# A change to a kernel

A Trainium2 kernel in raw Bass. Each change is traced through the code before it is run; then its result is given, and at the end why.

## The inputs

From the reference program:

~~~python
kernel_name = 'mk_vit_tower_d1_tok_img512_r4_93eed6'
~~~

The reference program's inputs, by name, type and shape:

~~~text
x: float32 [16, 3, 96, 96]
L0_tok_w: float32 [128, 768]
L0_tok_b: float32 [128]
L0_attn_w_q_u: float32 [128, 512]
L0_attn_w_k_u: float32 [128, 512]
L0_attn_w_v_u: float32 [128, 512]
L0_attn_w_q_c: float32 [128, 512]
L0_attn_w_k_c: float32 [128, 512]
L0_attn_w_v_c: float32 [128, 512]
L0_attn_w_out: float32 [512, 128]
L0_ffn_Wg: float32 [128, 8]
L0_ffn_W1: float32 [8, 128, 512]
L0_ffn_b1: float32 [8, 512]
L0_ffn_W2: float32 [8, 512, 128]
L0_ffn_b2: float32 [8, 128]
~~~

## The kernel

This version passes the check below. Parts that the changes do not touch are left out, as marked.

~~~python
from contextlib import ExitStack
import concourse.bass as bass
from concourse import mybir
P = 128
F32 = mybir.dt.float32
F32R = mybir.dt.float32r
ALU = mybir.AluOpType
ACT = mybir.ActivationFunctionType
AX_X = mybir.AxisListType.X
EPS = 1e-5
NEG = -1e30
QU, KU, VU, QC, KC, VC = range(6)
def vit_layer(nc, patches, tok_w, consts, small, w_qkv, w_out, w1, w2, out, dims):
    B, S, D, HEADS, DH, E, DFF, KP = (dims[k] for k in ("B", "S", "D", "HEADS", "DH", "E", "DFF", "KP"))
    T = B * S
    HT = T // 2
    CH = HEADS * DH // P
    CF = DFF // P
    NB = 4
    NG = B // NB
    GT = NB * S
    ROWS = P
    BLK = CH * (NB // 2)
    WIDE = BLK * S
    TT = 96
    NT = T // TT
    NCH = E * CF
    SCALE = float(DH) ** -0.5
    assert D == P and DH == 64 and S <= 64 and WIDE <= 512 and HT <= 512 and NT * TT == T and CF == 4
    with ExitStack() as ctx:
        def sb(name, shape, dt=F32):
            return ctx.enter_context(nc.sbuf_tensor(name, shape, dt))
        def sem(name):
            return ctx.enter_context(nc.semaphore(name))
        ps = ctx.enter_context(nc.psum_tensor("ps", [P, 8, 512], F32))
        patch_sb = sb("patch_sb", [P, KP, T])
        tok_w_sb = sb("tok_w_sb", [P, KP, D])
        const_sb = sb("const_sb", [P, 2 * P + 3 * S])
        small_sb = sb("small_sb", [P, 1 + 2 * E + E * CF])
# ... lines 40 to 45 left out
        w_qkv_sb = sb("w_qkv_sb", [P, 6, CH * P])
        w_qkv_hi = sb("w_qkv_hi", [P, 6, CH * P], F32R)
        w_qkv_lo = sb("w_qkv_lo", [P, 6, CH * P], F32R)
# ... lines 49 to 63 left out
        x_hi = sb("x_hi", [P, B, 64], F32R)
        x_lo = sb("x_lo", [P, B, 64], F32R)
# ... lines 66 to 92 left out
        def halves(tile, slots, start=0):
            flat = tile[:].rearrange("p a b -> p (a b)")[:, start:start + slots * T]
            return flat.rearrange("p (s h t) -> p s h t", s=slots, h=2)
        ga, gb = halves(patch_sb, 4), halves(patch_sb, 2, 4 * T)
        zb, hid = halves(w_qkv_sb, 2), halves(w_qkv_sb, 2, 2 * T)
        def split_parts(tile):
            w = tile[:].rearrange("p a b -> p (a b)")[:, T:T + 4 * P]
            return halves(tile, 1)[:, 0], w.rearrange("p (s n) -> p s n", s=2)
        xs_hi, w1_hi = split_parts(w_qkv_hi)
        xs_lo, w1_lo = split_parts(w_qkv_lo)
        w2_ring = sb("w2_ring", [P, 2, 2 * P])
        b2_sum = sb("b2_sum", [P, 1])
        b2_twice = sb("b2_twice", [P, 1])
        y = xs
        tokw_in, const_in, small_in = sem("tokw_in"), sem("const_in"), sem("small_in")
        patch_in = [sem(f"patch_in{k}") for k in range(KP)]
        qkv_in = [sem(f"qkv_in{k}") for k in range(6)]
        wout_in, w1_in, w2_in = sem("wout_in"), sem("w1_in"), sem("w2_in")
        stored = sem("stored")
        psum_clear, fills, masks_ready, xpads_ready = sem("psum_clear"), sem("fills"), sem("masks_ready"), sem("xpads_ready")
        qkv_hi_ready, qkv_split = sem("qkv_hi_ready"), sem("qkv_split")
        emb_done, res_ready = sem("emb_done"), sem("res_ready")
        cen_done, xc_ready, sq_ready, var_done, sd_ready, rstd_ready, ndiag_ready, norm_mm, xn_ready = (
            sem("cen_done"), sem("xc_ready"), sem("sq_ready"), sem("var_done"), sem("sd_ready"), sem("rstd_ready"),
            sem("ndiag_ready"), sem("norm_mm"), sem("xn_ready"))
        xhi_ready, x_split = sem("xhi_ready"), sem("x_split")
        part_done = sem("part_done")
        part_taken = [sem(f"part_taken{b}") for b in range(4)]
        look_done, sc_done, gate_done, su_done = sem("look_done"), sem("sc_done"), sem("gate_done"), sem("su_done")
        lookt_ready, look_ready, scm_ready, gate_ready = (
            sem("lookt_ready"), sem("look_ready"), sem("scm_ready"), sem("gate_ready"))
        sut_ready, su_ready, logit_ready, max_ready, shift_ready, exp_ready, sum_ready, inv_ready, prob_ready = (
            sem("sut_ready"), sem("su_ready"), sem("logit_ready"), sem("max_ready"), sem("shift_ready"),
            sem("exp_ready"), sem("sum_ready"), sem("inv_ready"), sem("prob_ready"))
        pt_done, pt_ready, pv_done, o_ready = sem("pt_done"), sem("pt_ready"), sem("pv_done"), sem("o_ready")
        proj_done = sem("proj_done")
        route_mm, route_step, route_exp, diag_ready, share_mm = (
            sem("route_mm"), sem("route_step"), sem("route_exp"), sem("diag_ready"), sem("share_mm"))
        xs_ready, xshi_ready, xs_split, ratio_ready = sem("xs_ready"), sem("xshi_ready"), sem("xs_split"), sem("ratio_ready")
        w1hi_ready, w1_split, w2_ready = sem("w1hi_ready"), sem("w1_split"), sem("w2_ready")
        up_done, down_done, zb_ready, ga_ready, gb_ready, hid_ready = (
            sem("up_done"), sem("down_done"), sem("zb_ready"), sem("ga_ready"), sem("gb_ready"),
            sem("hid_ready"))
        b2s_ready, b2_ready, y_ready = sem("b2s_ready"), sem("b2_ready"), sem("y_ready")
        ROUTE_STEPS = 12
        def pair(b, n):
            return ps[:, b:b + 2, 0:n]
        emb_ps = pair(0, HT)
        gate_ps, look_ps, sc_ps = pair(2, WIDE), pair(4, WIDE), pair(6, WIDE)
        su_ps, pt_ps, o_ps = gate_ps, look_ps, sc_ps
        attn_ps = pair(0, HT)
        HN = NT // 2
        def norm_banks(k, half):
            b = (2 + half, 4 + half, 6 + half) if k == 0 else (half, half, half)
            return ps[:, b[0], 0:HT], ps[0:TT, b[1], 0:HN], ps[:, b[2], 0:HT]
        def route_ps(half):
            return ps[0:TT, half, 0:HN * E].rearrange("p (n e) -> p n e", n=HN)
        down_ps, up_ps = pair(0, HT), (pair(2, HT), pair(4, HT))
        NQK = 5 * CH
        EARLY = 3 * CH
        def part_qk(h, k):
            return h * NQK + k + (2 if h == 1 and k >= EARLY else 0)
        def part_v(pair):
            return NQK + EARLY + pair if pair < 2 else 2 * NQK + pair
        def bank(part):
            if part > part_v(4):
                return 1
            return part % 4 if part < NQK else part % 2
        def by_vector(part):
            return part < NQK and part % 2 == 1
        def taken(eng, part):
            before = sum(bank(k) == bank(part) for k in range(part))
            eng.wait_ge(part_taken[bank(part)], before + 1)
        def bank_before(part):
            return max((k for k in range(part) if bank(k) == bank(part)), default=None)
        def split_mm(pe, dst, w, w_lo, x, x_lo, first=True, last=True):
            pe.matmul(dst, w, x, start=first, stop=False)
            pe.matmul(dst, w_lo, x, start=False, stop=False)
            return pe.matmul(dst, w, x_lo, start=False, stop=last)
        block = ctx.enter_context(nc.Block())
        @block.tensor
        def _(pe):
            def center(k, half):
                pe.wait_ge(res_ready, 2 * k + half + 1)
                pe.matmul(norm_banks(k, half)[0], centering, (h0, h1)[k][:, half], start=True, stop=True)\
                    .then_inc(cen_done, 1)
            def variance(k, half):
                pe.wait_ge(sq_ready, 2 * k + half + 1)
                for n in range(HN):
                    mm = pe.matmul(norm_banks(k, half)[1][:, n:n + 1], sq[:, half, n * TT:(n + 1) * TT],
                                   mean_w[:, 0:1], start=True, stop=True)
                mm.then_inc(var_done, 1)
            def spread_deviation(k, half):
                pe.wait_ge(ndiag_ready, 2 * k + half + 1)
                spread(norm_banks(k, half)[2], 0, half).then_inc(norm_mm, 1)
            def spread(dst, k, half):
                tiles = slice(half * HN, (half + 1) * HN)
                return pe.matmul(dst, ones[0:TT, :], diag[0:TT, k, tiles].rearrange("p n t -> p (n t)"),
                                 start=True, stop=True)
            pe.wait_ge(tokw_in, 16)
            for k in range(KP):
                pe.wait_ge(patch_in[k], 16)
                for half in range(2):
                    mm = pe.matmul(emb_ps[:, half], tok_w_sb[:, k], patch_sb[:, k, half * HT:(half + 1) * HT],
                                   start=(k == 0), stop=(k == KP - 1))
                    if k == KP - 1:
                        mm.then_inc(emb_done, 1)
            pe.wait_ge(psum_clear, 2)
            pe.wait_ge(const_in, 16)
            for half in range(2):
                center(0, half)
            pe.wait_ge(fills, 2)
            for half in range(2):
                variance(0, half)
            for half in range(2):
                spread_deviation(0, half)
            def project_qk(h, first, last):
                pe.wait_ge(x_split, h + 1)
                for k in range(first, last):
                    m, c = divmod(k, CH)
                    part = part_qk(h, k)
                    if h == 0 and c == 0:
                        pe.wait_ge(qkv_split, m + 1)
                    if bank_before(part) is not None:
                        taken(pe, bank_before(part))
                    ch, two = slice(c * P, (c + 1) * P), slice(h * B // 2, (h + 1) * B // 2)
                    split_mm(pe, ps[:, bank(part), 0:HT], w_qkv_hi[:, m, ch], w_qkv_lo[:, m, ch],
                             x_hi[:, two, 0:S], x_lo[:, two, 0:S]).then_inc(part_done, 1)
            def project_v(pair):
                part = part_v(pair)
                pe.wait_ge(qkv_split, 6)
                taken(pe, bank_before(part))
                two = slice(2 * pair, 2 * pair + 2)
                split_mm(pe, ps[:, bank(part), :], x_hi[:, two].rearrange("p b s -> p (b s)"),
                         x_lo[:, two].rearrange("p b s -> p (b s)"),
                         w_qkv_hi[:, VC], w_qkv_lo[:, VC]).then_inc(part_done, 1)
            def by_head(g, dst, a, b):
                for blk in range(BLK):
                    c, q = divmod(blk, NB // 2)
                    for hp in range(2):
                        for bp in range(2):
                            at = g * GT + (2 * q + bp) * S
                            rows = slice(64 * hp, 64 * hp + 64)
                            mm = pe.matmul(dst[64 * bp:64 * bp + S, hp, blk * S:(blk + 1) * S],
                                           qk[rows, a, c, at:at + S], qk[rows, b, c, at:at + S], start=True, stop=True)
                return mm
            def projected(g, *projections):
                for m in projections:
                    for c in range(CH):
                        taken(pe, part_qk(g // 2, m * CH + c))
            def look_scores(g):
                projected(g, QU, KU)
                if g == 1:
                    pe.wait_ge(lookt_ready, 1)
                if g >= 2:
                    pe.wait_ge(pt_ready, 2 * (g - 1))
                by_head(g, look_ps, KU, QU).then_inc(look_done, 1)
            def gate_scores(g):
                projected(g, VU, QC)
                if g == 0:
                    projected(g, KC)
                else:
                    pe.wait_ge(su_ready, g)
                by_head(g, gate_ps, VU, QC).then_inc(gate_done, 1)
            def causal_scores(g):
                projected(g, QC, KC)
                if g == 1:
                    pe.wait_ge(scm_ready, 1)
                if g >= 2:
                    pe.wait_ge(o_ready, 2 * (g - 1))
                by_head(g, sc_ps, QC, KC).then_inc(sc_done, 1)
            def gate_sums(g):
                pe.wait_ge(look_ready, g + 1)
                pe.wait_ge(gate_ready, g + 1)
                for hp in range(2):
                    for blk in range(BLK):
                        for bp in range(2):
                            rows, cols = slice(64 * bp, 64 * bp + 64), slice(blk * S, (blk + 1) * S)
                            mm = pe.matmul(su_ps[64 * bp:64 * bp + S, hp, cols], gate[rows, hp, cols],
                                           look[rows, hp, cols], start=True, stop=True)
                mm.then_inc(su_done, 1)
            def transpose_probs(g):
                if g < NG - 1:
                    pe.wait_ge(lookt_ready, g + 2)
                else:
                    pe.wait_ge(pt_ready, 2 * g)
                pe.wait_ge(prob_ready, g + 1)
                for hp in range(2):
                    for blk in range(BLK):
                        for bp in range(2):
                            rows, cols = slice(64 * bp, 64 * bp + 64), slice(blk * S, (blk + 1) * S)
                            mm = pe.matmul(pt_ps[64 * bp:64 * bp + S, hp, cols], soft[rows, g % 2, hp, cols],
                                           ident[rows, 64 * bp:64 * bp + S], start=True, stop=True)
                    mm.then_inc(pt_done, 1)
            def weighted_values(g):
                if g < NG - 1:
                    pe.wait_ge(scm_ready, g + 2)
                else:
                    pe.wait_ge(o_ready, 2 * g)
                for q in range(2):
                    taken(pe, part_v(2 * g + q))
                for hp in range(2):
                    pe.wait_ge(pt_ready, 2 * g + hp + 1)
                    for blk in range(BLK):
                        c, q = divmod(blk, NB // 2)
                        head = slice((2 * c + hp) * 64, (2 * c + hp + 1) * 64)
                        mm = pe.matmul(o_ps[64 * hp:64 * hp + 64, q, c * 2 * S:(c + 1) * 2 * S],
                                       v_sb[:, 2 * g + q, head], prob_t[:, hp, blk], start=True, stop=True)
                mm.then_inc(pv_done, 1)
            def project_out(g):
                half = g // 2
                cols = slice(g % 2 * GT, (g % 2 + 1) * GT)
                pe.wait_ge(o_ready, 2 * (g + 1))
                pe.wait_ge(wout_in, 16)
                taken(pe, part_v(B // 4) if half == 0 else part_v(B // 2 - 1))
                for c in range(CH):
                    mm = pe.matmul(attn_ps[:, half, cols], w_out_sb[:, c], o_t[:, c, g * GT:(g + 1) * GT],
                                   start=(c == 0), stop=(c == CH - 1))
                mm.then_inc(proj_done, 1)
            def route(half):
                pe.wait_ge(xn_ready, 3 + half)
                for n in range(HN):
                    at = half * HT + n * TT
                    mm = pe.matmul(route_ps(half)[:, n], xn2[:, at:at + TT], w_gate, start=True, stop=True)
                mm.then_inc(route_mm, 1)
            def spread_share(half):
                pe.wait_ge(diag_ready, 2 * half + 1)
                spread(ps[:, half, 0:HT], 0, half).then_inc(share_mm, 1)
            def spread_ratio(half):
                pe.wait_ge(diag_ready, 2 * half + 2)
                pe.wait_ge(xs_ready, half + 1)
                spread(ps[:, half, 0:HT], 1, half).then_inc(share_mm, 1)
            project_qk(0, 0, NQK)
            look_scores(0)
            project_qk(1, 0, 1)
            gate_scores(0)
            project_qk(1, 1, 2)
            causal_scores(0)
            project_qk(1, 2, 4)
            gate_sums(0)
            project_qk(1, 4, 5)
            look_scores(1)
            project_qk(1, 5, 6)
            gate_scores(1)
            project_qk(1, 6, 7)
            causal_scores(1)
            project_qk(1, 7, 9)
            gate_sums(1)
            project_qk(1, 9, 12)
# ... lines 342 to 362 left out
            project_v(5)
            variance(1, 0)
            causal_scores(3)
            project_v(6)
            gate_sums(3)
            transpose_probs(2)
            spread_deviation(1, 0)
            weighted_values(2)
            project_v(7)
            route(0)
            project_out(2)
            transpose_probs(3)
            weighted_values(3)
            spread_share(0)
            spread_ratio(0)
            project_out(3)
            center(1, 1)
            variance(1, 1)
            spread_deviation(1, 1)
            route(1)
            spread_share(1)
            spread_ratio(1)
            def up(e, c):
                n = e * CF + c
                slot, at = c // 2, slice((c % 2) * P, (c % 2 + 1) * P)
                pe.wait_ge(w1_split, 2 * e + slot + 1)
                if not (isinstance(n, int) and n < 2):
                    pe.wait_ge(zb_ready, n - 1)
                for half in range(2):
                    mm = split_mm(pe, up_ps[c % 2][:, half], w1_hi[:, slot, at], w1_lo[:, slot, at],
                                  xs_hi[:, half], xs_lo[:, half])
                mm.then_inc(up_done, 1)
            def down(e, c):
                n = e * CF + c
                slot, at = c // 2, slice((c % 2) * P, (c % 2 + 1) * P)
                first, last = isinstance(n, int) and n == 0, isinstance(n, int) and n == NCH - 1
                pe.wait_ge(w2_ready, 2 * e + slot + 1)
                pe.wait_ge(hid_ready, n + 1)
                for half in range(2):
                    mm = pe.matmul(down_ps[:, half], w2_ring[:, slot, at], hid[:, c % 2, half], start=first, stop=last)
                mm.then_inc(down_done, 1)
            pe.wait_ge(xs_split, 2)
            for c in range(CF):
# ... lines 406 to 414 left out
            for c in range(CF):
                down(E - 1, c)
        @block.scalar
        def _(act):
            nc.scalar.preload_act_table(ACT.Sqrt)
            act.wait_ge(small_in, 16)
            for half in range(2):
                act.wait_ge(emb_done, half + 1)
                nc.scalar.activation(h0[:, half], emb_ps[:, half], ACT.Identity, bias=tok_b).then_inc(res_ready, 1)
            def take_centered(k, half):
                act.wait_ge(cen_done, 2 * k + half + 1)
                nc.scalar.copy(xc[:, half], norm_banks(k, half)[0]).then_inc(xc_ready, 1)
            def deviation(k, half):
                act.wait_ge(var_done, 2 * k + half + 1)
                nc.scalar.activation(sd[0:TT, half * HN:(half + 1) * HN], norm_banks(k, half)[1], ACT.Sqrt,
                                     bias=eps[0:TT]).then_inc(sd_ready, 1)
            for half in range(2):
                take_centered(0, half)
            act.wait_ge(fills, 3)
            for half in range(2):
                deviation(0, half)
            nc.scalar.preload_act_table(ACT.Tanh)
            def take_qk(h, first, last):
                for k in range(first, last):
                    m, c = divmod(k, CH)
                    part = part_qk(h, k)
                    if by_vector(part):
                        continue
                    act.wait_ge(part_done, part + 1)
                    nc.scalar.copy(qk[:, m, c, h * HT:(h + 1) * HT], ps[:, bank(part), 0:HT])\
                        .then_inc(part_taken[bank(part)], 1)
            def take_v(pair):
                act.wait_ge(part_done, part_v(pair) + 1)
                nc.scalar.copy(v_sb[:, pair], ps[:, bank(part_v(pair)), :]).then_inc(part_taken[bank(part_v(pair))], 1)
            def lookahead(g):
                act.wait_ge(look_done, g + 1)
                if g >= 1:
                    act.wait_ge(su_done, g)
                nc.scalar.activation(look[0:ROWS], look_ps[0:ROWS], ACT.Tanh, scale=SCALE / 2)\
                    .then_inc(lookt_ready, 1)
            def gate_tanh(g):
                act.wait_ge(su_done, g + 1)
                if g >= 2:
                    act.wait_ge(pt_done, 2 * (g - 1))
                nc.scalar.activation(soft[0:ROWS, g % 2], su_ps[0:ROWS], ACT.Tanh, scale=0.5).then_inc(sut_ready, 1)
            def exponent(g):
                act.wait_ge(shift_ready, g + 1)
                nc.scalar.activation(soft[0:ROWS, g % 2], soft[0:ROWS, g % 2], ACT.Exp, scale=SCALE).then_inc(exp_ready, 1)
            def take_probs(g):
                for hp in range(2):
                    act.wait_ge(pt_done, 2 * g + hp + 1)
                    if g == 0:
                        act.wait_ge(fills, 4)
                    if g >= 1:
                        act.wait_ge(pv_done, g)
                    for bp in range(2):
                        rows = slice(64 * bp, 64 * bp + S)
                        ins = nc.scalar.copy(prob_t[rows, hp, :, bp], pt_ps[rows, hp].rearrange("p (n s) -> p n s", s=S))
                    ins.then_inc(pt_ready, 1)
            def take_o(g):
                act.wait_ge(pv_done, g + 1)
                for q in range(2):
                    at = o_t[:].rearrange("p c (g q w) -> p c g q w", g=NG, q=2)
                    nc.scalar.copy(at[:, :, g, q], o_ps[:, q].rearrange("p (c w) -> p c w", c=CH)).then_inc(o_ready, 1)
            def route_exponent(half):
                act.wait_ge(route_step, half * ROUTE_STEPS + 2)
                tiles = slice(half * HN, (half + 1) * HN)
                nc.scalar.activation(g_exp[0:TT, tiles], g_shift[0:TT, tiles], ACT.Exp).then_inc(route_exp, 1)
            def take_ratio(half):
                act.wait_ge(share_mm, 2 * half + 2)
                nc.scalar.copy(ratio[:, half], ps[:, half, 0:HT]).then_inc(ratio_ready, 1)
            take_qk(0, 0, NQK)
            lookahead(0)
            take_qk(1, 0, 4)
            gate_tanh(0)
            take_qk(1, 4, 5)
            lookahead(1)
            take_qk(1, 5, 7)
            exponent(0)
            take_qk(1, 7, 9)
            gate_tanh(1)
            take_qk(1, 9, 12)
            take_probs(0)
            take_v(0)
            take_v(1)
            take_qk(1, 12, 14)
            exponent(1)
            take_o(0)
# ... lines 503 to 515 left out
            take_v(5)
            deviation(1, 0)
            nc.scalar.preload_act_table(ACT.Tanh)
            take_v(6)
            gate_tanh(3)
            take_probs(2)
            take_o(2)
            take_v(7)
            exponent(3)
            route_exponent(0)
            nc.scalar.preload_act_table(ACT.Sqrt)
            take_probs(3)
            take_o(3)
            take_ratio(0)
            take_centered(1, 1)
            deviation(1, 1)
            nc.scalar.preload_act_table(ACT.Exp)
            route_exponent(1)
            nc.scalar.preload_act_table(ACT.Gelu)
            take_ratio(1)
            def gelu_first(n, c):
                s = c % 2
                act.wait_ge(up_done, n + 1)
                if not (isinstance(n, int) and n < 4):
                    act.wait_ge(hid_ready, n - 3)
                act.nop(nofuse=True)
                nc.scalar.activation(ga[:, c], up_ps[s], ACT.Gelu, bias=b1_sb[:, bass.ds(n, 1)]).then_inc(ga_ready, 1)
            def gelu_second(n, s):
                act.wait_ge(zb_ready, n + 1)
                if not (isinstance(n, int) and n < 2):
                    act.wait_ge(hid_ready, n - 1)
                act.nop(nofuse=True)
                nc.scalar.activation(gb[:, s], zb[:, s], ACT.Gelu, bias=b1_sb[:, bass.ds(n, 1)]).then_inc(gb_ready, 1)
            def step(n, c):
                s = c % 2
                gelu_first(n, c)
                if not (isinstance(n, int) and n < 1):
                    gelu_second(n - 1, 1 - s)
            for c in range(CF):
                step(c, c)
            with act.Fori(1, E) as e:
                for c in range(CF):
                    step(e * CF + c, c)
            gelu_second(NCH - 1, 1)
        @block.vector
        def _(dve):
            nc.vector.memset(mean_w[:], 1.0 / D).then_inc(fills, 1)
            nc.vector.memset(ones[:], 1.0).then_inc(fills, 1)
            nc.vector.memset(eps[:], EPS).then_inc(fills, 1)
            nc.vector.memset(x_hi[:, :, S:].bitcast(F32), 0.0).then_inc(xpads_ready, 1)
            nc.vector.memset(x_lo[:, :, S:].bitcast(F32), 0.0).then_inc(xpads_ready, 1)
            for above in (32, 96):
                nc.vector.memset(ps[above:above + 32, 2:8, 0:WIDE], 0.0).then_inc(psum_clear, 1)
            nc.vector.memset(prob_t[:], 0.0).then_inc(fills, 1)
            dve.wait_ge(const_in, 16)
            nc.vector.tensor_copy(
                masks[:], const_sb[:, 2 * P:].rearrange("p (k o s) -> p k o s", k=3, o=1).broadcast_to([P, 3, BLK, S]))\
                .then_inc(masks_ready, 1)
            dve.wait_ge(small_in, 16)
            nc.vector.reduce_sum(b2_sum[:], b2_sb, AX_X).then_inc(b2s_ready, 1)
            dve.wait_ge(b2s_ready, 1)
            nc.vector.tensor_scalar(b2_twice[:], b2_sum[:], 2.0, None, ALU.mult).then_inc(b2_ready, 1)
            def square(k, half):
                dve.wait_ge(xc_ready, 2 * k + half + 1)
                nc.vector.tensor_tensor(sq[:, half], xc[:, half], xc[:, half], ALU.mult).then_inc(sq_ready, 1)
            def deviation(k, half):
                tiles = slice(half * HN, (half + 1) * HN)
                dve.wait_ge(sd_ready, 2 * k + half + 1)
                nc.vector.reciprocal(rstd[0:TT, tiles], sd[0:TT, tiles]).then_inc(rstd_ready, 1)
                dve.wait_ge(rstd_ready, 2 * k + half + 1)
                spread_out(0, rstd, half).then_inc(ndiag_ready, 1)
            def normed(k, half):
                dve.wait_ge(norm_mm, 2 * k + half + 1)
                nc.vector.tensor_tensor((xn, xn2)[k][:, half * HT:(half + 1) * HT], xc[:, half],
                                        norm_banks(k, half)[2], ALU.mult).then_inc(xn_ready, 1)
            def spread_out(k, by_token, half):
                tiles, n = slice(half * HN, (half + 1) * HN), HN
                return nc.vector.tensor_tensor(
                    diag[0:TT, k, tiles],
                    ident[0:TT, 0:TT].rearrange("p (o t) -> p o t", o=1).broadcast_to([TT, n, TT]),
                    by_token[0:TT, tiles].rearrange("p (n o) -> p n o", o=1).broadcast_to([TT, n, TT]), ALU.mult)
            def split_x(h):
                images = slice(h * B // 2, (h + 1) * B // 2)
                x = xn[:, h * HT:(h + 1) * HT].rearrange("p (b s) -> p b s", s=S)
                dve.wait_ge(xn_ready, h + 1)
                nc.vector.tensor_copy(x_hi[:, images, 0:S], x).then_inc(xhi_ready, 1)
                dve.wait_ge(xhi_ready, h + 1)
                nc.vector.tensor_tensor(x_lo[:, images, 0:S], x, x_hi[:, images, 0:S].bitcast(F32), ALU.subtract)\
                    .then_inc(x_split, 1)
            for half in range(2):
                square(0, half)
            for half in range(2):
                deviation(0, half)
            for half in range(2):
                normed(0, half)
                split_x(half)
            def take_qk():
                for part in filter(by_vector, range(NQK)):
                    m, c = divmod(part, CH)
                    dve.wait_ge(part_done, part + 1)
                    nc.vector.tensor_copy(qk[:, m, c, 0:HT], ps[:, bank(part), 0:HT])\
                        .then_inc(part_taken[bank(part)], 1)
            def over(mask):
                return mask.rearrange("p (o w) -> p o w", o=1).broadcast_to([ROWS, 2, WIDE])
            def wide(rows):
                return rows[0:ROWS].rearrange("p (n o) -> p n o", o=1).broadcast_to([ROWS, 2 * BLK, S])
            def soft_blocks(g):
                return soft[0:ROWS, g % 2].rearrange("p h (n s) -> p (h n) s", s=S)
            def mask_look(g):
                dve.wait_ge(lookt_ready, g + 1)
                nc.vector.scalar_tensor_tensor(look[0:ROWS], look[0:ROWS], 1.0, over(look_mask), ALU.add, ALU.mult)\
                    .then_inc(look_ready, 1)
            def mask_scores(g):
                dve.wait_ge(sc_done, g + 1)
                if g >= 1:
                    dve.wait_ge(logit_ready, g)
                nc.vector.tensor_tensor(sc_m[0:ROWS], sc_ps[0:ROWS], over(causal_mask), ALU.add)\
                    .then_inc(scm_ready, 1)
            def mask_gate(g):
                dve.wait_ge(gate_done, g + 1)
                if g >= 1:
                    dve.wait_ge(su_done, g)
                nc.vector.tensor_tensor(gate[0:ROWS], gate_ps[0:ROWS], over(gate_mask), ALU.mult)\
                    .then_inc(gate_ready, 1)
            def logits(g):
# ... lines 641 to 649 left out
                dve.wait_ge(max_ready, g + 1)
                nc.vector.tensor_tensor(soft_blocks(g), soft_blocks(g), wide(row_max), ALU.subtract)\
                    .then_inc(shift_ready, 1)
            def normalise(g):
                dve.wait_ge(exp_ready, g + 1)
                nc.vector.tensor_reduce(row_sum[0:ROWS], soft_blocks(g), AX_X, ALU.add).then_inc(sum_ready, 1)
                dve.wait_ge(sum_ready, g + 1)
                nc.vector.reciprocal(row_inv[0:ROWS], row_sum[0:ROWS]).then_inc(inv_ready, 1)
                dve.wait_ge(inv_ready, g + 1)
                nc.vector.tensor_tensor(soft_blocks(g), soft_blocks(g), wide(row_inv), ALU.mult).then_inc(prob_ready, 1)
            take_qk()
            dve.wait_ge(masks_ready, 1)
            mask_look(0)
            mask_gate(0)
            mask_scores(0)
            def residual(half):
                dve.wait_ge(proj_done, 2 * half + 2)
                nc.vector.tensor_tensor(h1[:, half], attn_ps[:, half], h0[:, half], ALU.add).then_inc(res_ready, 1)
            steps = 0
            def done(ins):
                nonlocal steps
                steps += 1
                ins.then_inc(route_step, 1)
                dve.wait_ge(route_step, steps)
            def over_experts(v):
                return v.rearrange("p (n o) -> p n o", o=1).broadcast_to([TT, HN, E])
            def of_half(tile, half):
                return tile[0:TT, half * HN:(half + 1) * HN]
            def router_logits(half):
                dve.wait_ge(route_mm, half + 1)
                done(nc.vector.tensor_reduce(of_half(g_max, half), route_ps(half), AX_X, ALU.max))
                done(nc.vector.tensor_tensor(of_half(g_shift, half), route_ps(half), over_experts(of_half(g_max, half)),
                                             ALU.subtract))
# ... lines 683 to 702 left out
            def first_share(half):
                dve.wait_ge(share_mm, 2 * half + 1)
                nc.vector.tensor_tensor(xs[:, half], xn2[:, half * HT:(half + 1) * HT], ps[:, half, 0:HT], ALU.mult)\
                    .then_inc(xs_ready, 1)
                dve.wait_ge(xs_ready, half + 1)
                nc.vector.tensor_copy(xs_hi[:, half], xs[:, half]).then_inc(xshi_ready, 1)
                dve.wait_ge(xshi_ready, half + 1)
                nc.vector.tensor_tensor(xs_lo[:, half], xs[:, half], xs_hi[:, half].bitcast(F32), ALU.subtract)\
                    .then_inc(xs_split, 1)
# ... lines 712 to 739 left out
            def second_share(n, s):
                dve.wait_ge(ga_ready, n + 1)
                if not (isinstance(n, int) and n < 2):
                    dve.wait_ge(gb_ready, n - 1)
                nc.vector.tensor_tensor(zb[:, s], up_ps[s], ratio, ALU.mult).then_inc(zb_ready, 1)
            def hidden_sum(n, c):
                s = c % 2
                dve.wait_ge(gb_ready, n + 1)
                if not (isinstance(n, int) and n < 2):
                    dve.wait_ge(down_done, n - 1)
                nc.vector.tensor_tensor(hid[:, s], ga[:, c], gb[:, s], ALU.add).then_inc(hid_ready, 1)
            def step(n, c):
                s = c % 2
                second_share(n, s)
                if not (isinstance(n, int) and n < 1):
                    hidden_sum(n - 1, (c - 1) % CF)
# ... lines 756 to 762 left out
            dve.wait_ge(down_done, NCH)
            for half in range(2):
                nc.vector.scalar_tensor_tensor(y[:, half], down_ps[:, half], b2_twice[:, 0:1], h1[:, half],
                                               ALU.add, ALU.add).then_inc(y_ready, 1)
        @block.gpsimd
        def _(pool):
            for m in range(6):
                pool.wait_ge(qkv_in[m], 16)
                nc.gpsimd.tensor_scalar(w_qkv_hi[:, m], w_qkv_sb[:, m], 1.0, 0.0, ALU.mult, ALU.add)\
                    .then_inc(qkv_hi_ready, 1)
                pool.wait_ge(qkv_hi_ready, m + 1)
                nc.gpsimd.tensor_tensor(w_qkv_lo[:, m], w_qkv_sb[:, m], w_qkv_hi[:, m].bitcast(F32), ALU.subtract)\
                    .then_inc(qkv_split, 1)
            def split_w1(e, slot):
                h = 2 * e + slot
                src = w1_sb[:, bass.ds(h * 2 * P, 2 * P)]
                if not (isinstance(h, int) and h < 2):
                    pool.wait_ge(up_done, 2 * h - 2)
                nc.gpsimd.tensor_copy(w1_hi[:, slot], src).then_inc(w1hi_ready, 1)
                pool.wait_ge(w1hi_ready, h + 1)
                pool.nop(nofuse=True)
                nc.gpsimd.tensor_tensor(w1_lo[:, slot], src, w1_hi[:, slot].bitcast(F32), ALU.subtract)\
                    .then_inc(w1_split, 1)
            def take_w2(e, slot):
                h = 2 * e + slot
                if not (isinstance(h, int) and h < 2):
                    pool.wait_ge(down_done, 2 * h - 2)
                pool.nop(nofuse=True)
                nc.gpsimd.tensor_copy(w2_ring[:, slot], w2_sb[:, bass.ds(h * 2 * P, 2 * P)]).then_inc(w2_ready, 1)
            pool.wait_ge(w1_in, 16)
            pool.wait_ge(w2_in, 16)
            pool.wait_ge(part_done, 2 * NQK + B // 2)
            for slot in range(2):
                split_w1(0, slot)
            for slot in range(2):
                take_w2(0, slot)
            for slot in range(2):
                split_w1(1, slot)
            with pool.Fori(1, E - 1) as e:
                for slot in range(2):
                    take_w2(e, slot)
                    split_w1(e + 1, slot)
            for slot in range(2):
                take_w2(E - 1, slot)
        @block.sync
        def _(sp):
            sp.dma_start(tok_w_sb[:], tok_w).then_inc(tokw_in, 16)
            for k in range(KP):
                sp.dma_start(patch_sb[:, k], patches[:, k]).then_inc(patch_in[k], 16)
                if k == 0:
                    sp.dma_start(small_sb[:], small).then_inc(small_in, 16)
                if k == 2:
                    sp.dma_start(const_sb[:], consts).then_inc(const_in, 16)
            for m in range(6):
                sp.dma_start(w_qkv_sb[:, m], w_qkv[m]).then_inc(qkv_in[m], 16)
            sp.dma_start(w_out_sb[:], w_out).then_inc(wout_in, 16)
            sp.dma_start(w1_sb[:].rearrange("p (e f) -> p e f", e=E), w1).then_inc(w1_in, 16)
            sp.dma_start(w2_sb[:], w2).then_inc(w2_in, 16)
            for half in range(2):
                sp.wait_ge(y_ready, half + 1)
                sp.dma_start(out[:, half * HT:(half + 1) * HT], y[:, half]).then_inc(stored, 16)
            sp.wait_ge(stored, 32)
def constants(S):
    import numpy as np
    row, col = np.arange(S)[:, None], np.arange(S)[None, :]
    scale = np.float32(64) ** -0.5
    masks = np.zeros((P, 3, S), np.float32)
    for base in (0, 64):
        masks[base:base + S, 0] = np.where(row <= col, scale, 0)
        masks[base:base + S, 1] = np.where(row > col, 0.5, 0)
        masks[base:base + S, 2] = np.where(col <= row, 0, NEG)
    center = np.eye(P) - 1.0 / P
    return np.concatenate([center, np.eye(P), masks.reshape(P, 3 * S)], axis=1).astype(np.float32)
def kernel(**inputs):
# ... lines 837 to 840 left out
    B, C, H, W = x.shape
    pz = 16
    D = inputs["L0_tok_w"].shape[0]
    hp, wp = H // pz, W // pz
    S = hp * wp
    E, _, DFF = inputs["L0_ffn_W1"].shape
    K = C * pz * pz
    KP = K // P
    HD = inputs["L0_attn_w_q_u"].shape[1]
    dims = dict(B=B, S=S, D=D, HEADS=HD // 64, DH=64, E=E, DFF=DFF, KP=KP)
    def a(name):
        return np.asarray(inputs[name])
    patches = x.reshape(B, C, hp, pz, wp, pz).transpose(1, 3, 5, 0, 2, 4).reshape(KP, P, B * S).transpose(1, 0, 2)
    tok_w = a("L0_tok_w").T.reshape(KP, P, D).transpose(1, 0, 2)
    small = np.concatenate([a("L0_tok_b").reshape(P, 1), a("L0_ffn_b2").T, a("L0_ffn_Wg"),
                            a("L0_ffn_b1").reshape(E * DFF // P, P).T], axis=1)
# ... lines 857 to 866 left out
    ap = {k: nc.dram_tensor(k, v.shape, mybir.dt.from_np(v.dtype), kind="ExternalInput").ap() for k, v in arrays.items()}
    out = nc.dram_tensor("out", (D, B * S), F32, kind="ExternalOutput").ap()
# ... lines 869 to 874 left out
~~~

## The check

Each version is built for the chip and then run in the instruction-level simulator with its race detector on. The run must end, and the outputs must be finite and agree with the reference within bounds. A version can fail by a data race, a semaphore race, a deadlock, NaN or inf, wrong values, a read of memory that it has not written, or a refusal by the build. The simulator fills memory that was never written with NaN and refuses most reads of bytes that still belong to an earlier tile.

## Change 1, to the kernel above

~~~diff
--- before.py
+++ after.py
@@ -105,12 +105,13 @@
         b2_twice = sb("b2_twice", [P, 1])
         y = xs
         tokw_in, const_in, small_in = sem("tokw_in"), sem("const_in"), sem("small_in")
-        patch_in = [sem(f"patch_in{k}") for k in range(KP)]
+        patch_in = [[sem(f"patch_in{half}_{k}") for k in range(KP // 2)] for half in range(2)]
         qkv_in = [sem(f"qkv_in{k}") for k in range(6)]
         wout_in, w1_in, w2_in = sem("wout_in"), sem("w1_in"), sem("w2_in")
         stored = sem("stored")
-        psum_clear, fills, masks_ready, xpads_ready = sem("psum_clear"), sem("fills"), sem("masks_ready"), sem("xpads_ready")
+        psum_clear, fills, masks_ready, zeros_ready = sem("psum_clear"), sem("fills"), sem("masks_ready"), sem("zeros_ready")
         qkv_hi_ready, qkv_split = sem("qkv_hi_ready"), sem("qkv_split")
+        first_hi_ready, first_split = sem("first_hi_ready"), sem("first_split")
         emb_done, res_ready = sem("emb_done"), sem("res_ready")
         cen_done, xc_ready, sq_ready, var_done, sd_ready, rstd_ready, ndiag_ready, norm_mm, xn_ready = (
             sem("cen_done"), sem("xc_ready"), sem("sq_ready"), sem("var_done"), sem("sd_ready"), sem("rstd_ready"),
@@ -134,17 +135,18 @@
             sem("up_done"), sem("down_done"), sem("zb_ready"), sem("ga_ready"), sem("gb_ready"),
             sem("hid_ready"))
         b2s_ready, b2_ready, y_ready = sem("b2s_ready"), sem("b2_ready"), sem("y_ready")
+        WARMUPS = 12
         ROUTE_STEPS = 12
         def pair(b, n):
             return ps[:, b:b + 2, 0:n]
-        emb_ps = pair(0, HT)
+        emb_ps = pair(4, HT)
         gate_ps, look_ps, sc_ps = pair(2, WIDE), pair(4, WIDE), pair(6, WIDE)
         su_ps, pt_ps, o_ps = gate_ps, look_ps, sc_ps
         attn_ps = pair(0, HT)
         HN = NT // 2
         def norm_banks(k, half):
-            b = (2 + half, 4 + half, 6 + half) if k == 0 else (half, half, half)
-            return ps[:, b[0], 0:HT], ps[0:TT, b[1], 0:HN], ps[:, b[2], 0:HT]
+            b = (6, 0)[k] + half
+            return ps[:, b, 0:HT], ps[0:TT, b, 0:HN], ps[:, b, 0:HT]
         def route_ps(half):
             return ps[0:TT, half, 0:HN * E].rearrange("p (n e) -> p n e", n=HN)
         down_ps, up_ps = pair(0, HT), (pair(2, HT), pair(4, HT))
@@ -158,6 +160,7 @@
             if part > part_v(4):
                 return 1
             return part % 4 if part < NQK else part % 2
+        EARLY_M = 2
         def by_vector(part):
             return part < NQK and part % 2 == 1
         def taken(eng, part):
@@ -189,30 +192,24 @@
                 tiles = slice(half * HN, (half + 1) * HN)
                 return pe.matmul(dst, ones[0:TT, :], diag[0:TT, k, tiles].rearrange("p n t -> p (n t)"),
                                  start=True, stop=True)
-            pe.wait_ge(tokw_in, 16)
-            for k in range(KP):
-                pe.wait_ge(patch_in[k], 16)
-                for half in range(2):
+            def embed(half, first, last):
+                for k in range(2 * first, 2 * last):
+                    if k % 2 == 0:
+                        pe.wait_ge(patch_in[half][k // 2], 16)
                     mm = pe.matmul(emb_ps[:, half], tok_w_sb[:, k], patch_sb[:, k, half * HT:(half + 1) * HT],
                                    start=(k == 0), stop=(k == KP - 1))
-                    if k == KP - 1:
-                        mm.then_inc(emb_done, 1)
-            pe.wait_ge(psum_clear, 2)
-            pe.wait_ge(const_in, 16)
-            for half in range(2):
-                center(0, half)
-            pe.wait_ge(fills, 2)
-            for half in range(2):
-                variance(0, half)
-            for half in range(2):
-                spread_deviation(0, half)
+                if last == KP // 2:
+                    mm.then_inc(emb_done, 1)
             def project_qk(h, first, last):
                 pe.wait_ge(x_split, h + 1)
                 for k in range(first, last):
                     m, c = divmod(k, CH)
                     part = part_qk(h, k)
                     if h == 0 and c == 0:
-                        pe.wait_ge(qkv_split, m + 1)
+                        if m < EARLY_M:
+                            pe.wait_ge(first_split, m + 1)
+                        else:
+                            pe.wait_ge(qkv_split, m - EARLY_M + 1)
                     if bank_before(part) is not None:
                         taken(pe, bank_before(part))
                     ch, two = slice(c * P, (c + 1) * P), slice(h * B // 2, (h + 1) * B // 2)
@@ -220,7 +217,7 @@
                              x_hi[:, two, 0:S], x_lo[:, two, 0:S]).then_inc(part_done, 1)
             def project_v(pair):
                 part = part_v(pair)
-                pe.wait_ge(qkv_split, 6)
+                pe.wait_ge(qkv_split, 6 - EARLY_M)
                 taken(pe, bank_before(part))
                 two = slice(2 * pair, 2 * pair + 2)
                 split_mm(pe, ps[:, bank(part), :], x_hi[:, two].rearrange("p b s -> p (b s)"),
@@ -322,7 +319,27 @@
                 pe.wait_ge(diag_ready, 2 * half + 2)
                 pe.wait_ge(xs_ready, half + 1)
                 spread(ps[:, half, 0:HT], 1, half).then_inc(share_mm, 1)
-            project_qk(0, 0, NQK)
+            pe.wait_ge(zeros_ready, 1)
+            for _ in range(WARMUPS):
+                pe.matmul(ps[:, 0, :], x_hi[:, 0:2].rearrange("p b s -> p (b s)"),
+                          x_hi[:, 0:8].rearrange("p b s -> p (b s)"), start=True, stop=True)
+            pe.wait_ge(psum_clear, 2)
+            pe.wait_ge(tokw_in, 16)
+            embed(0, 0, 3)
+            embed(1, 0, 1)
+            pe.wait_ge(const_in, 16)
+            center(0, 0)
+            embed(1, 1, 2)
+            pe.wait_ge(fills, 2)
+            variance(0, 0)
+            embed(1, 2, 3)
+            spread_deviation(0, 0)
+            center(0, 1)
+            project_qk(0, 0, 2)
+            variance(0, 1)
+            project_qk(0, 2, 4)
+            spread_deviation(0, 1)
+            project_qk(0, 4, NQK)
             look_scores(0)
             project_qk(1, 0, 1)
             gate_scores(0)
@@ -374,9 +391,9 @@
             transpose_probs(3)
             weighted_values(3)
             spread_share(0)
-            spread_ratio(0)
             project_out(3)
             center(1, 1)
+            spread_ratio(0)
             variance(1, 1)
             spread_deviation(1, 1)
             route(1)
@@ -418,7 +435,7 @@
         def _(act):
             nc.scalar.preload_act_table(ACT.Sqrt)
             act.wait_ge(small_in, 16)
-            for half in range(2):
+            def take_embedded(half):
                 act.wait_ge(emb_done, half + 1)
                 nc.scalar.activation(h0[:, half], emb_ps[:, half], ACT.Identity, bias=tok_b).then_inc(res_ready, 1)
             def take_centered(k, half):
@@ -428,12 +445,6 @@
                 act.wait_ge(var_done, 2 * k + half + 1)
                 nc.scalar.activation(sd[0:TT, half * HN:(half + 1) * HN], norm_banks(k, half)[1], ACT.Sqrt,
                                      bias=eps[0:TT]).then_inc(sd_ready, 1)
-            for half in range(2):
-                take_centered(0, half)
-            act.wait_ge(fills, 3)
-            for half in range(2):
-                deviation(0, half)
-            nc.scalar.preload_act_table(ACT.Tanh)
             def take_qk(h, first, last):
                 for k in range(first, last):
                     m, c = divmod(k, CH)
@@ -483,7 +494,16 @@
             def take_ratio(half):
                 act.wait_ge(share_mm, 2 * half + 2)
                 nc.scalar.copy(ratio[:, half], ps[:, half, 0:HT]).then_inc(ratio_ready, 1)
-            take_qk(0, 0, NQK)
+            take_embedded(0)
+            take_centered(0, 0)
+            act.wait_ge(fills, 3)
+            deviation(0, 0)
+            take_embedded(1)
+            take_centered(0, 1)
+            take_qk(0, 0, 2)
+            deviation(0, 1)
+            nc.scalar.preload_act_table(ACT.Tanh)
+            take_qk(0, 2, NQK)
             lookahead(0)
             take_qk(1, 0, 4)
             gate_tanh(0)
@@ -526,8 +546,8 @@
             nc.scalar.preload_act_table(ACT.Sqrt)
             take_probs(3)
             take_o(3)
+            take_centered(1, 1)
             take_ratio(0)
-            take_centered(1, 1)
             deviation(1, 1)
             nc.scalar.preload_act_table(ACT.Exp)
             route_exponent(1)
@@ -559,13 +579,13 @@
             gelu_second(NCH - 1, 1)
         @block.vector
         def _(dve):
+            nc.vector.memset(x_hi[:].bitcast(F32), 0.0).then_inc(zeros_ready, 1)
+            for above in (32, 96):
+                nc.vector.memset(ps[above:above + 32, 2:8, 0:WIDE], 0.0).then_inc(psum_clear, 1)
             nc.vector.memset(mean_w[:], 1.0 / D).then_inc(fills, 1)
             nc.vector.memset(ones[:], 1.0).then_inc(fills, 1)
             nc.vector.memset(eps[:], EPS).then_inc(fills, 1)
-            nc.vector.memset(x_hi[:, :, S:].bitcast(F32), 0.0).then_inc(xpads_ready, 1)
-            nc.vector.memset(x_lo[:, :, S:].bitcast(F32), 0.0).then_inc(xpads_ready, 1)
-            for above in (32, 96):
-                nc.vector.memset(ps[above:above + 32, 2:8, 0:WIDE], 0.0).then_inc(psum_clear, 1)
+            nc.vector.memset(x_lo[:].bitcast(F32), 0.0).then_inc(zeros_ready, 1)
             nc.vector.memset(prob_t[:], 0.0).then_inc(fills, 1)
             dve.wait_ge(const_in, 16)
             nc.vector.tensor_copy(
@@ -602,15 +622,8 @@
                 dve.wait_ge(xhi_ready, h + 1)
                 nc.vector.tensor_tensor(x_lo[:, images, 0:S], x, x_hi[:, images, 0:S].bitcast(F32), ALU.subtract)\
                     .then_inc(x_split, 1)
-            for half in range(2):
-                square(0, half)
-            for half in range(2):
-                deviation(0, half)
-            for half in range(2):
-                normed(0, half)
-                split_x(half)
-            def take_qk():
-                for part in filter(by_vector, range(NQK)):
+            def take_qk(first, last):
+                for part in filter(by_vector, range(first, last)):
                     m, c = divmod(part, CH)
                     dve.wait_ge(part_done, part + 1)
                     nc.vector.tensor_copy(qk[:, m, c, 0:HT], ps[:, bank(part), 0:HT])\
@@ -657,7 +670,23 @@
                 nc.vector.reciprocal(row_inv[0:ROWS], row_sum[0:ROWS]).then_inc(inv_ready, 1)
                 dve.wait_ge(inv_ready, g + 1)
                 nc.vector.tensor_tensor(soft_blocks(g), soft_blocks(g), wide(row_inv), ALU.mult).then_inc(prob_ready, 1)
-            take_qk()
+            for m in range(EARLY_M):
+                dve.wait_ge(qkv_in[m], 16)
+                nc.vector.tensor_copy(w_qkv_hi[:, m], w_qkv_sb[:, m]).then_inc(first_hi_ready, 1)
+                dve.wait_ge(first_hi_ready, m + 1)
+                nc.vector.tensor_tensor(w_qkv_lo[:, m], w_qkv_sb[:, m], w_qkv_hi[:, m].bitcast(F32), ALU.subtract)\
+                    .then_inc(first_split, 1)
+            square(0, 0)
+            deviation(0, 0)
+            normed(0, 0)
+            split_x(0)
+            square(0, 1)
+            take_qk(0, 2)
+            deviation(0, 1)
+            take_qk(2, 4)
+            normed(0, 1)
+            split_x(1)
+            take_qk(4, NQK)
             dve.wait_ge(masks_ready, 1)
             mask_look(0)
             mask_gate(0)
@@ -766,11 +795,11 @@
                                                ALU.add, ALU.add).then_inc(y_ready, 1)
         @block.gpsimd
         def _(pool):
-            for m in range(6):
+            for m in range(EARLY_M, 6):
                 pool.wait_ge(qkv_in[m], 16)
                 nc.gpsimd.tensor_scalar(w_qkv_hi[:, m], w_qkv_sb[:, m], 1.0, 0.0, ALU.mult, ALU.add)\
                     .then_inc(qkv_hi_ready, 1)
-                pool.wait_ge(qkv_hi_ready, m + 1)
+                pool.wait_ge(qkv_hi_ready, m - EARLY_M + 1)
                 nc.gpsimd.tensor_tensor(w_qkv_lo[:, m], w_qkv_sb[:, m], w_qkv_hi[:, m].bitcast(F32), ALU.subtract)\
                     .then_inc(qkv_split, 1)
             def split_w1(e, slot):
@@ -807,14 +836,23 @@
         @block.sync
         def _(sp):
             sp.dma_start(tok_w_sb[:], tok_w).then_inc(tokw_in, 16)
-            for k in range(KP):
-                sp.dma_start(patch_sb[:, k], patches[:, k]).then_inc(patch_in[k], 16)
-                if k == 0:
-                    sp.dma_start(small_sb[:], small).then_inc(small_in, 16)
-                if k == 2:
-                    sp.dma_start(const_sb[:], consts).then_inc(const_in, 16)
-            for m in range(6):
+            def load_patches(half, k):
+                cols = slice(half * HT, (half + 1) * HT)
+                sp.dma_start(patch_sb[:, 2 * k:2 * k + 2, cols], patches[:, 2 * k:2 * k + 2, cols])\
+                    .then_inc(patch_in[half][k], 16)
+            def load_qkv(m):
                 sp.dma_start(w_qkv_sb[:, m], w_qkv[m]).then_inc(qkv_in[m], 16)
+            for k in range(KP // 2):
+                load_patches(0, k)
+            sp.dma_start(small_sb[:], small).then_inc(small_in, 16)
+            sp.dma_start(const_sb[:], consts).then_inc(const_in, 16)
+            load_qkv(0)
+            load_patches(1, 0)
+            load_qkv(1)
+            for k in range(1, KP // 2):
+                load_patches(1, k)
+            for m in range(2, 6):
+                load_qkv(m)
             sp.dma_start(w_out_sb[:], w_out).then_inc(wout_in, 16)
             sp.dma_start(w1_sb[:].rearrange("p (e f) -> p e f", e=E), w1).then_inc(w1_in, 16)
             sp.dma_start(w2_sb[:], w2).then_inc(w2_in, 16)
~~~

### Trace

1. Hunks in diff order.
- `patch_in` becomes `[half][k]`, 2 x 3 semaphores. `xpads_ready` becomes `zeros_ready`. `first_hi_ready` and `first_split` are new.
- `WARMUPS = 12`; `emb_ps` moves from banks 0-1 to 4-5. `norm_banks(0, half)` uses bank 6+half for all three results; k=1 still uses bank `half`.
- `EARLY_M = 2`: weights m=0,1 are split on the vector engine, m=2..5 on gpsimd, with renumbered waits.
- PE: `embed`, a warm-up loop into bank 0, a new opening order, and `spread_ratio(0)` after `center(1, 1)`.
- ACT: `take_embedded`, a new opening order, and `take_ratio(0)` after `take_centered(1, 1)`.
- DVE: memsets reordered and widened over all of `x_hi`/`x_lo`; `take_qk(first, last)`; a new opening order.
- SP: patches loaded as pairs of k per half, with weights interleaved.

2. Dimensions. `embed(.., 3)` and the KP check give KP=6. Pairs 0..7 give B=16, NG=4. `project_qk(1, 9, 12)` with `EARLY` fits CH=4, NQK=20. The aliases over `w_qkv_sb` (6*512 = 3072 floats = 4T) fit T=768, S=48, HT=WIDE=384, HN=4. The argument does not need the exact value of S.

3. Warm-up: are the operands written? `nc.vector.memset(x_hi[:].bitcast(F32), 0.0).then_inc(zeros_ready, 1)` fills 16*64 floats, and the PE waits for `zeros_ready` 1. The operands have 128 and 512 columns; the output is `ps[:, 0, :]`, exactly one 2 KiB bank. The DVE clear covers banks 2:8, so bank 0 is untouched by it. The second `zeros_ready` increment comes from a later instruction in the same strict FIFO, so it cannot satisfy the wait first.

4. Does `split_x(0)` overwrite `x_hi` while warm-ups read it? It waits for `xn_ready` 1, produced by `normed(0, 0)`, which waits for `norm_mm` 1 from a PE matmul issued after the warm-ups. The Trainium skill's TensorE page states that matmuls start and complete in program order. The reads are finished.

5. The `x_lo` memset now overlaps `split_x`'s write, and nobody waits for `zeros_ready` 2. Is the pair ordered? After that memset the DVE runs `reduce_sum(...).then_inc(b2s_ready, 1)` and `dve.wait_ge(b2s_ready, 1)`. The memset is earlier in the strict FIFO, so it is complete before the split begins. The pads that `project_v` reads are covered likewise through `x_split`.

6. Embedding. `pe.wait_ge(psum_clear, 2)` precedes `embed`, so banks 4 and 5 are not being cleared. `embed(0, 0, 3)` runs k=0..5, waiting on `patch_in[0][0..2]`; each DMA fills `2k:2k+2` of its half. `embed(1, 0, 1)`, `(1, 1, 2)` and `(1, 2, 3)` run k=0-1, 2-3, 4-5; start falls only at k=0 and stop only at 5. Matmuls between them go to bank 6, so bank 5's open group keeps its bits. `emb_done` reaches 1, then 2.

7. One norm bank per half: is anything overwritten before it is read? Half 0: center writes bank 6; ACT copies it and raises `xc_ready`; `square` raises `sq_ready` 1; variance writes columns 0:4; ACT reads after `var_done` 1; `sd_ready`, `rstd_ready`, `ndiag_ready` follow; spread overwrites bank 6; `normed` reads after `norm_mm` 1. Every overwrite follows the previous reader's signal. Half 1 is the same chain in bank 7 with counts of 2.

8. Deadlock in the opening, run together. PE finishes embed(0); ACT raises `res_ready` 1; center(0,0); ACT `xc_ready` 1; DVE, past its two weight splits which need only DMAs and itself, squares; variance(0,0); ACT passes `fills` 3 and gives `sd_ready` 1; DVE gives `ndiag_ready` 1; PE, after the last embed, spreads; DVE raises `x_split` 1. ACT takes embed(1), so center(0,1) runs with `res_ready` 2, and ACT gives `xc_ready` 2. PE projects parts 0,1 into banks 0,1; DVE squares half 1 before taking part 1, and ACT takes part 0 before `deviation(0, 1)`. Variance(0,1) has `sq_ready` 2. Parts 2,3 use banks 2,3 with no predecessor. DVE runs `deviation(0, 1)` first, then takes part 3; the spread runs; `normed(0, 1)` and `split_x(1)` follow. Part 4 waits for `part_taken[0]` 1, already given. No cycle.

9. Weight counts. m=0,1 wait for `first_split` 1 and 2. m=2 waits for `qkv_split` 1, m=4 for 3, and gpsimd delivers m=2..5 as 1..4. `project_v` waits for 4, which includes VC. `qkv_hi_ready` uses `m - EARLY_M + 1`. The DVE copy from F32 into F32R has the same form as `split_x`; the subtraction takes the rounded value, so high plus low still restores the weight.

10. Aliases over the weights. `w1_hi` begins at float T inside m=1, now written by DVE and later by gpsimd. Gpsimd first waits for `part_done` 48 = 40 + 8; PE had waited for `first_split` 2 before those parts, so both writing and reading are over. `xs_hi` is written by DVE after `share_mm`, later than every `project_qk` and `project_v` on PE.

11. Score banks. `look_scores(0)` writes banks 4,5 after parts taken by ACT, whose embed reads precede them in its queue. `causal_scores(0)` writes 6,7 after odd parts taken by DVE, which runs `normed` first. Rows 48..63 and 112..127 of banks 2..7 still get the clear before any later writes, so none is unwritten.

12. Tail. `spread_share(0)` gives `share_mm` 1 and `spread_ratio(0)` gives 2 as before; both use bank 0, and `xs_ready` 1 guards the second. `project_out(3)` and `center(1, 1)` use bank 1. Does ACT block PE? `take_centered(1, 1)` needs `cen_done` 4, from `res_ready` 4, from `proj_done` 4, from `take_o(3)`, which ACT has already issued. `take_ratio(0)` then needs `share_mm` 2, which PE issues next. The DVE order between these is partly left out (712-739); a `ratio_ready` wait ahead of `residual(1)` would matter, but none is printed.

13. Remaining points. ACT copies parts before `Sqrt` in `deviation(0, 1)` and only then preloads Tanh; the ScalarE skill page lists copy in every table set. `fills` keeps its order mean_w, ones, eps, prob_t. The old name `xpads_ready` is waited on by no printed line.

14. Weighing. No fault was established. The riskiest new access is the whole-tile `x_lo` memset under `split_x`, closed by `dve.wait_ge(b2s_ready, 1)`; next is the single norm bank, closed by the chain in step 7. The expected result is a pass, with the unseen DVE tail as the remaining doubt.

Verdict before the run: it passes the check (chance of passing: 88 in 100).

### Result

The version passed the check.

## Why change 1 passed

A near version failed with a data race:

~~~text
PsumBankConflict: PSUM bank conflict (core 0): PE WRITE(ps) and the earlier DVE WRITE(ps) both use PSUM bank 7, partitions 32-63, and nothing orders them: the earlier instruction is DVE instruction #6 and engine PE is only synchronized with DVE instructions through #1.
Prior Instruction I-1718 : DVE Memset out=[dt.float32@ps_set+132096:[[4096, 32], [512, 6], [1, 288]]] mode=Const constant=0  update:S[psum_clear]++1
[cut]
~~~

From that version to this one:

~~~diff
--- before.py
+++ after.py
@@ -322,10 +322,10 @@
             pe.wait_ge(zeros_ready, 1)
             for _ in range(WARMUPS):
-                pe.matmul(ps[:, 7, :], x_hi[:, 0:2].rearrange("p b s -> p (b s)"),
+                pe.matmul(ps[:, 0, :], x_hi[:, 0:2].rearrange("p b s -> p (b s)"),
                           x_hi[:, 0:8].rearrange("p b s -> p (b s)"), start=True, stop=True)
+            pe.wait_ge(psum_clear, 2)
             pe.wait_ge(tokw_in, 16)
             embed(0, 0, 3)
             embed(1, 0, 1)
-            pe.wait_ge(psum_clear, 2)
             pe.wait_ge(const_in, 16)
             center(0, 0)
@@ -581,10 +581,10 @@
         def _(dve):
             nc.vector.memset(x_hi[:].bitcast(F32), 0.0).then_inc(zeros_ready, 1)
+            for above in (32, 96):
+                nc.vector.memset(ps[above:above + 32, 2:8, 0:WIDE], 0.0).then_inc(psum_clear, 1)
             nc.vector.memset(mean_w[:], 1.0 / D).then_inc(fills, 1)
             nc.vector.memset(ones[:], 1.0).then_inc(fills, 1)
             nc.vector.memset(eps[:], EPS).then_inc(fills, 1)
             nc.vector.memset(x_lo[:].bitcast(F32), 0.0).then_inc(zeros_ready, 1)
-            for above in (32, 96):
-                nc.vector.memset(ps[above:above + 32, 2:8, 0:WIDE], 0.0).then_inc(psum_clear, 1)
             nc.vector.memset(prob_t[:], 0.0).then_inc(fills, 1)
             dve.wait_ge(const_in, 16)
~~~

The easiest break is PE writing a PSUM bank that DVE is still clearing: `ps[above:above + 32, 2:8, 0:WIDE]` covers banks 2 to 7. Before `psum_clear`, PE waits only for `zeros_ready` 1, which proves no more than the `x_hi` memset. Two facts keep this version right. The warm-ups write `ps[:, 0, :]`, a bank outside the clear. `pe.wait_ge(psum_clear, 2)` stands before `embed`, whose banks are now 4 and 5.

The near version aimed the warm-ups at bank 7, ahead of that wait. Its message names a DVE memset of 32 partitions by 6 banks by 288 columns, DVE instruction #6, with PE synchronized only through #1. Counting that version's memsets, #1 is `x_hi` and #6 the first PSUM clear. The PE instruction is cut, but only the warm-ups write bank 7 before the wait, so they are it by the code.

There `embed` also preceded the wait; that pair's conflict alone was not run. Moving the memsets earlier changes timing; still behind the `x_hi` memset, it orders nothing for PE's warm-ups.

The deciding rule is in the message and the PSUM skill page: accesses by two engines to one bank and 32-partition quadrant must be ordered. In the kernel before change 1, the embedding matmuls used banks 0 and 1, and the wait preceded `center`.

On a chip. No chip run of this version is shown, and a pass in the simulator leaves that open.

The trace in hindsight. The forecast was right. Step 3 (bank 0 lies outside the clear) and step 6 (`psum_clear` before `embed`) decided it, though step 14 ranked `x_lo` as riskiest.

Step 2 guessed sizes: "T=768, S=48, HT=WIDE=384, HN=4" is false. The message prints 288 columns, so with BLK=8, S=36, HT=288, T=576, NT=6 and HN=3; 4T is 2304, not 3072. Step 7's "columns 0:4" is therefore 0:3. Step 11's "Rows 48..63 and 112..127" are 36..63 and 100..127, still inside the clear.

Step 12 left the DVE tail open; the pass settles it for the simulator, along with the `x_lo` memset and the single norm bank.

To carry over. When accumulators or warm-up matmuls move to other PSUM banks, compare each new bank with the banks a start-up clear covers, and check that the wait on that clear precedes the first write there.
